# A change to a kernel

A Trainium2 kernel in raw Bass. Each change is traced through the code before it is run; then its result is given, and at the end why.

## The inputs

From the reference program:

~~~python
kernel_name = 'mk_xattn_ffn_d4_seqx_r8_7b8e86'
~~~

The reference program's inputs, by name, type and shape:

~~~text
x: float32 [16, 128, 128]
ctx_1024: float32 [16, 128, 128]
mask_Bx1xSxS2_bf0: bool [16, 1, 128, 128]
L0_xattn_Wq: float32 [128, 512]
L0_xattn_Wk: float32 [128, 512]
L0_xattn_Wv: float32 [128, 512]
L0_xattn_Wo: float32 [512, 128]
L0_xattn_bo: float32 [128]
L0_ffn_gate_w: float32 [8, 128]
L0_ffn_wg: float32 [8, 64, 128]
L0_ffn_wu: float32 [8, 64, 128]
L0_ffn_wd: float32 [8, 128, 64]
L0_ffn_sg: float32 [64, 128]
L0_ffn_su: float32 [64, 128]
L0_ffn_sd: float32 [128, 64]
L1_xattn_wq: float32 [128, 128]
L1_xattn_bq: float32 [128]
L1_xattn_wk: float32 [128, 128]
L1_xattn_bk: float32 [128]
L1_xattn_wv: float32 [128, 128]
L1_xattn_bv: float32 [128]
L1_ffn_gate_w: float32 [512, 128]
L1_ffn_up_w: float32 [512, 128]
L1_ffn_down_w: float32 [128, 512]
L1_ffn_s_in: float32 [1]
L1_ffn_s_in_down: float32 [1]
L2_xattn_w_q: float32 [128, 128]
L2_xattn_b_q: float32 [128]
L2_xattn_w_k: float32 [128, 128]
L2_xattn_b_k: float32 [128]
L2_xattn_w_v: float32 [128, 128]
L2_xattn_b_v: float32 [128]
L2_xattn_w_o: float32 [128, 128]
L2_xattn_b_o: float32 [128]
L2_ffn_weight: float32 [128, 128]
L2_ffn_bias: float32 [128]
L3_xattn_Wq: float32 [8, 128, 16]
L3_xattn_bq: float32 [8, 16]
L3_xattn_Wk: float32 [8, 128, 16]
L3_xattn_bk: float32 [8, 16]
L3_xattn_Wv: float32 [8, 128, 16]
L3_xattn_bv: float32 [8, 16]
L3_xattn_Wo: float32 [128, 128]
L3_ffn_w1: float32 [512, 128]
L3_ffn_b1: float32 [512]
L3_ffn_w2: float32 [128, 512]
L3_ffn_b2: float32 [128]
~~~

## The kernel

This version passes the check below. Parts that the changes do not touch are left out, as marked.

~~~python
from contextlib import ExitStack
import concourse.bass as bass
from concourse import mybir
F32 = mybir.dt.float32
BF16 = mybir.dt.bfloat16
U8 = mybir.dt.uint8
U32 = mybir.dt.uint32
ALU = mybir.AluOpType
ACT = mybir.ActivationFunctionType
AX = mybir.AxisListType
B = 16
T = 128
D = 128
P = 128
SLOTS = 4
LN_EPS = 1e-5
H0, D0 = 8, 64
H1, D1 = 16, 8
H3, D3 = 8, 16
E0, F0 = 8, 64
F1 = 512
UNIT = 4
BLK = 16
FP4_MAX, FP8_MAX = 6.0, 448.0
MASKED = 2.0 ** 100
# ... lines 26 to 28 left out
EXPONENT = 0x7F800000
TIES_UP = 1.0 + 2.0 ** -22
TERMS = ((0, 3), (1, 2), (2, 1))
# ... lines 32 to 36 left out
        if name not in self.made:
            self.made[name] = self.make(f"{self.prefix}_{name}")
        return self.made[name]
def build_kernel(nc, a, out, scratch_q, scratch_k, stop=8):
    ctx = ExitStack()
    with ctx:
        def sb(name, shape, dt=F32):
            return ctx.enter_context(nc.sbuf_tensor(name, shape, dt))
        def sem(name):
            return ctx.enter_context(nc.semaphore(name))
        bank = [ctx.enter_context(nc.psum_tensor(f"bank{i}", [P, 512], F32)) for i in range(8)]
# ... lines 48 to 62 left out
        bias_cols = keep("bias_cols", a["bias_cols"], [P, 6], group=loads)
# ... lines 64 to 97 left out
        xn_t = sb("xn_t", [P, SLOTS, T])
# ... lines 99 to 103 left out
        q_parts = sb("q_parts", [P, SLOTS, 3, T], BF16)
        resid = sb("resid", [P, SLOTS, 3, T])
        q_stack = sb("q_stack", [P, SLOTS, H1, T], BF16)
        k_stack = sb("k_stack", [P, SLOTS, H1, T], BF16)
# ... lines 108 to 116 left out
        v3_slot = k_parts[:, :, :, :, :].rearrange("p s l j k -> p (s l j k)")[:, 0:SLOTS * 512].bitcast(F32)
        v3_slot = v3_slot.rearrange("p (s u j e) -> p s u j e", s=SLOTS, u=2, j=UNIT)
# ... lines 119 to 132 left out
        HID, Y = slice(0, F1), slice(F1, W4)
# ... lines 134 to 139 left out
        GROUP = 4
# ... lines 141 to 147 left out
        in_k = k_stack[:, :, :, :].rearrange("p s h k -> p (s h k)").bitcast(F32)
        in_q = q_stack[:, :, :, :].rearrange("p s h k -> p (s h k)").bitcast(F32)
        WQ, NQ = 3 * F1, 3 * F1 // BLK
# ... lines 151 to 160 left out
        def on(k, s):
            return 0 <= k - s < B
        def wait(eng, s, value):
            if isinstance(value, int) and value <= 0:
                return
            eng.wait_ge(s, value)
        def pipeline(eng, step, last):
            for t in range(SLOTS):
                step(t, t, 0)
            with eng.Fori(0, B // SLOTS - 1) as i:
                for j in range(SLOTS):
                    step(i * SLOTS + (SLOTS + j), SLOTS + j, i + 1)
            for t in range(B, B + last):
                step(t, t, t // SLOTS)
        loaded, loaded_later = sem("loaded"), sem("loaded_later")
        ln_var, ln_rstd = sem("ln_var"), sem("ln_rstd")
        x_done = sem("x_done")
        n_loads, n_later = len(loads), len(later)
# ... lines 179 to 183 left out
        prep = sems("prep", "ones bf stats all scales quant tr_ps tr zero")
        S = [sems(f"l{i}", "q_ps q_h q_r parts s mx sh shT_ps shT "
                           "st p v av ot oq_ps att attT_ps attT o_ps") for i in range(4)]
        ln = sems("ln", "xn xnT_ps xnT")
        L0x = sems("l0x", "k_ps k v_ps v vv_ps vv kk_ps kk_h kk_r kk_parts")
        F = [sems(f"f{i}", "xn yT_ps yT g_ps u_ps s_ps sg h hh hT_ps hT hs o_ps "
# ... lines 190 to 192 left out
        def blocks(ap, n):
            return ap.rearrange("p (n b) -> p n b", b=BLK)
        def per_block(ap, n):
            return ap.rearrange("p (n o) -> p n o", o=1).to_broadcast([P, n, BLK])
# ... lines 197 to 200 left out
        def held(eng, name, s, value):
            if isinstance(value, int) and value <= 0:
                return
            eng.wait_ge(s, value)
            eng.sem_inc(gate[name], 1)
        Q_SAVES = len(TERMS)
        K_SAVES = 3 * len(TERMS)
        PER_SEQ = 16 * 2
# ... lines 209 to 211 left out
            return 16 * (B // SLOTS) + PER_SEQ * (B // SLOTS) * (layer - 1) + PER_SEQ * (c + 1)
        def q_saved_count(layer, c):
            return 16 * Q_SAVES * ((B // SLOTS) * (layer - 1) + c + 1)
        def cyc(c, k, d):
            return c + (k - d) // SLOTS - k // SLOTS
        block = ctx.enter_context(nc.Block())
        @block.sync
        def _(sp):
# ... lines 220 to 239 left out
            for s in range(SLOTS):
                sp.wait_ge(k_saved[s], K_SAVES * 16 * B // SLOTS)
            for layer in range(1, 4):
                if stop <= 2 * layer:
                    break
                H, d = (H1, D1) if layer < 3 else (H3, D3)
                sm = S[layer]
                if layer == 1:
# ... lines 248 to 268 left out
                                 scratch_q[s].rearrange("j (d h) k -> (j d) h k", h=H)
                                 ).then_inc(slot_loaded[s], 16)
                pipeline(sp, stacks, 0)
            sp.wait_ge(x_done, B * stop)
            sp.dma_start(out.rearrange("b t d -> t b d"), x_sb[:, :, :]).then_inc(loaded, 16)
            sp.wait_ge(loaded, 16 * (n_loads + 1))
        @block.tensor
        def _(pe):
# ... lines 277 to 362 left out
                    last = mm(bank[4][32 * j:32 * j + w, cols], v, probs[:, (s * U + u) % 4, j * T:(j + 1) * T],
                              start=layer < 3, stop=True, skip_group_check=True)
                last.then_inc(sm["av"], 1)
            def attention(layer):
                sm = S[layer]
                U = (H0 if layer in (0, 3) else H1) // UNIT
                wq = None if layer == 0 else proj[:, layer - 1, :]
                def step(t, k, c):
                    sA, sM, sP, sD = (k % SLOTS), (k - 2) % SLOTS, (k - 3) % SLOTS, (k - 4) % SLOTS
                    def turn_xn():
                        pe.wait_ge(ln["xn"], layer * B + t + 1)
                        if layer:
                            dst = bank[6]
                        else:
                            dst = bank[7]
                            if on(k, 4):
# ... lines 379 to 382 left out
                    def query():
                        pe.wait_ge(ln["xnT"], layer * B + t + 1)
                        wait(pe, sm["q_r"], t)
                        mm(bank[6][:, 0:T], wq, xn_t[:, sA, :], start=True, stop=True).then_inc(sm["q_ps"], 1)
                    def M(u):
                        n = (t - 2) * U + u
                        if u == 0 and layer:
# ... lines 390 to 410 left out
                    def AV(u):
                        values(sm, layer, U, (t - 3) * U + u, sP, u, t - 3)
# ... lines 413 to 522 left out
                        if A: query()
                        if Do: out_project()
                        if Po: AV(1)
                pipeline(pe, step, 4)
            def ffn1():
                f = F[1]
                def step(t, k, c):
                    s1, s3 = (k - 1) % SLOTS, (k - 3) % SLOTS
                    gb, ub = bank[2 + 2 * (s1 % 2)], bank[3 + 2 * (s1 % 2)]
                    if on(k, 1) or on(k, 3):
                        pe.wait_ge(f["hh"], t)
                    if on(k, 1):
                        tr(bank_bf[0][:, 0:P], dst4[:, s1, Y], ident_bf[:, :]).then_inc(f["yT_ps"], 1)
                    if on(k, 3):
                        for j in range(4):
                            last = tr(bank_bf[6][:, j * P:(j + 1) * P], dst4[:, s1, j * P:(j + 1) * P], ident_bf[:, :])
                        last.then_inc(f["hT_ps"], 1)
                    if on(k, 1):
                        pe.wait_ge(f["yT"], t)
                        wait(pe, f["h"], t - 2)
                        mm(gb[:, :], yq_t[:, s1, :], wgu1_q[:, 0, :], start=True, stop=True).then_inc(f["g_ps"], 1)
                        mm(ub[:, :], yq_t[:, s1, :], wgu1_q[:, 1, :], start=True, stop=True).then_inc(f["u_ps"], 1)
                    if on(k, 3):
                        pe.wait_ge(f["hT"], t - 2)
                        wait(pe, x_done, 3 * B + t - 3)
                        for j in range(4):
                            last = mm(bank[7][:, 128:256], hq_t[:, s3, j * P:(j + 1) * P], wd1_q[:, j, :],
                                      start=j == 0, stop=j == 3)
                        last.then_inc(f["o_ps"], 1)
                pipeline(pe, step, 4)
            def ffn0():
                f = F[0]
                def step(t, k, c):
                    s0, s1, s3 = k % SLOTS, (k - 1) % SLOTS, (k - 3) % SLOTS
# ... lines 557 to 584 left out
                            last = mm(o, att_t[:, s3, j * P:(j + 1) * P], wd0[:, j, :], start=False,
                                      stop=j == 3, skip_group_check=True)
                        last.then_inc(f["o_ps"], 1)
                pipeline(pe, step, 4)
            def ffn2():
                f = F[2]
                def products(g):
                    pe.wait_ge(f["yT"], g + 1)
                    wait(pe, x_done, 5 * B + (g - 1) * GROUP)
                    for j in range(GROUP):
                        last = mm(bank[6 + g % 2][:, j * D:(j + 1) * D], yt8[:, g, j * T:(j + 1) * T], w2_q[:, :],
                                  start=True, stop=True)
                    last.then_inc(f["o_ps"], 1)
                for g in range(B // GROUP):
                    pe.wait_ge(f["xn"], g + 1)
                    wait(pe, f["yT"], g - 1)
                    for j in range(GROUP):
                        last = tr(bank_bf[g % 2][:, j * P:(j + 1) * P], yq8[:, g, j * D:(j + 1) * D], ident_bf[:, :])
                    last.then_inc(f["yT_ps"], 1)
                    if g:
                        products(g - 1)
                products(B // GROUP - 1)
            def ffn3():
                f = F[3]
                def step(t, k, c):
                    s1, s3 = (k - 1) % SLOTS, (k - 3) % SLOTS
                    if on(k, 1):
                        pe.wait_ge(f["xn"], t)
                        tr(bank_bf[0][:, 0:P], yq[:, s1, :], ident_bf[:, :]).then_inc(f["yT_ps"], 1)
                    if on(k, 3):
                        pe.wait_ge(f["hh"], t - 2)
                        for j in range(4):
                            last = tr(bank_bf[6][:, j * P:(j + 1) * P], hq[:, s3, j * P:(j + 1) * P], ident_bf[:, :])
                        last.then_inc(f["hT_ps"], 1)
                    if on(k, 1):
                        pe.wait_ge(f["yT"], t)
                        wait(pe, f["h"], t - 2)
                        mm(bank[2 + s1 % 2][:, :], yq_t[:, s1, :], w31_q[:, :], start=True, stop=True
                           ).then_inc(f["g_ps"], 1)
                    if on(k, 3):
                        pe.wait_ge(f["hT"], t - 2)
                        wait(pe, x_done, 7 * B + t - 3)
                        for j in range(4):
                            last = mm(bank[7][:, 128:256], hq_t[:, s3, j * P:(j + 1) * P], w32_q[:, j, :],
                                      start=j == 0, stop=j == 3)
                        last.then_inc(f["o_ps"], 1)
                pipeline(pe, step, 4)
            ffn = (ffn0, ffn1, ffn2, ffn3)
            attention(0)
            pe.wait_ge(loaded_later, 16 * n_later)
            turn_weights()
            for half in range(1, stop):
                ffn[half // 2]() if half % 2 else attention(half // 2)
        @block.scalar
        def _(act):
            activation = nc.scalar.activation
            act.wait_ge(loaded, 16 * n_loads)
            def turned_weights():
                for g in range(3):
                    act.wait_ge(prep["tr_ps"], g + 1)
                    dst = wd1_q[:, :, :].rearrange("p c n -> p (c n)") if g == 2 else wgu1_q[:, g, :]
                    activation(dst, bank_bf[0][:, 0:F1], ACT.Copy).then_inc(prep["tr"], 1)
            def attention(layer):
                sm = S[layer]
                U = (H0 if layer in (0, 3) else H1) // UNIT
                d = {0: D0, 1: D1, 2: D1, 3: D3}[layer]
                def step(t, k, c):
# ... lines 652 to 669 left out
                    def xn_turned():
                        if on(k, 0):
                            wait(act, sm["q_ps"], t - 3)
                            act.wait_ge(ln["xnT_ps"], layer * B + t + 1)
                            activation(xn_t[:, sA, :], bank[6 if layer else 7][:, 0:T], ACT.Copy).then_inc(ln["xnT"], 1)
                    def query():
                        if not on(k, 0):
                            return
                        if layer == 0:
                            wait(act, sm["st"], (t - 3) * U)
                            act.wait_ge(sm["q_ps"], t + 1)
                            activation(q0[:, sA, 0:512], bank[7][:, :], ACT.Copy).then_inc(sm["q_h"], 1)
                            return
                        if layer > 1 or not isinstance(c, int) or c > 0:
                            act.wait_ge(q_saved[sA], q_saved_count(layer, c) - 16 * Q_SAVES)
                        act.wait_ge(sm["q_ps"], t + 1)
                        activation(q_parts[:, sA, 0, :], bank[6][:, 0:T], ACT.Identity,
                                   bias=bias_cols[:, layer - 1:layer]).then_inc(sm["q_h"], 1)
                    if layer and on(k, 4):
                        act.wait_ge(sm["av"], (t - 3) * U)
# ... lines 690 to 712 left out
                        act.wait_ge(L0x["v_ps"], t + 1)
                        activation(v0[:, sA, :, 0:D0], bank[7][:, :].rearrange("p (h d) -> p h d", h=H0), ACT.Copy
                                   ).then_inc(L0x["v"], 1)
                pipeline(act, step, 4)
            def ffn1():
                f = F[1]
                def step(t, k, c):
                    s1, s3 = (k - 1) % SLOTS, (k - 3) % SLOTS
                    gb = bank[2 + 2 * (s1 % 2)]
                    if on(k, 1):
                        act.wait_ge(f["yT_ps"], t)
                        activation(yq_t[:, s1, :], bank_bf[0][:, 0:P], ACT.Copy).then_inc(f["yT"], 1)
                    if on(k, 3):
                        act.wait_ge(f["hT_ps"], t - 2)
                        activation(hq_t[:, s3, :], bank_bf[6][:, 0:F1], ACT.Copy).then_inc(f["hT"], 1)
                    if on(k, 1):
                        act.wait_ge(f["g_ps"], t)
                        activation(gated[:, s1, 0:F1], gb[:, :], ACT.Silu, scale=w_scale[:, 5:6]
                                   ).then_inc(f["sg"], 1)
                pipeline(act, step, 4)
            def ffn0():
                f = F[0]
                def step(t, k, c):
                    s0, s1, s3 = k % SLOTS, (k - 1) % SLOTS, (k - 3) % SLOTS
                    if on(k, 3):
                        act.wait_ge(f["hT_ps"], t - 2)
                        activation(att_t[:, s3, :], bank[6][:, :], ACT.Copy).then_inc(f["hT"], 1)
                    if on(k, 1):
                        act.wait_ge(f["g_ps"], t)
                        activation(gated[:, s1, 0:F1], bank[2 + 2 * (s1 % 2)][:, :], ACT.Silu)
                        act.wait_ge(f["e"], 2 * t - 1)
                        activation(gated[:, s1, F1:F1 + F0], from_x[:, s1, 8:8 + F0], ACT.Silu).then_inc(f["sg"], 1)
                    if on(k, 0):
                        act.wait_ge(f["yT_ps"], t + 1)
                        wait(act, f["u_ps"], t - 3)
                        activation(xn_t[:, s0, :], bank[0][:, 0:P], ACT.Copy).then_inc(f["yT"], 1)
                pipeline(act, step, 4)
            def ffn2():
                f = F[2]
                for g in range(B // GROUP):
                    act.wait_ge(f["yT_ps"], g + 1)
                    activation(yt8[:, g, :], bank_bf[g % 2][:, 0:GROUP * T], ACT.Copy).then_inc(f["yT"], 1)
            def ffn3():
                f = F[3]
                def step(t, k, c):
                    s1, s2, s3 = (k - 1) % SLOTS, (k - 2) % SLOTS, (k - 3) % SLOTS
                    if on(k, 1):
                        act.wait_ge(f["yT_ps"], t)
                        activation(yq_t[:, s1, :], bank_bf[0][:, 0:P], ACT.Copy).then_inc(f["yT"], 1)
                    if on(k, 3):
                        act.wait_ge(f["hT_ps"], t - 2)
                        activation(hq_t[:, s3, :], bank_bf[6][:, 0:F1], ACT.Copy).then_inc(f["hT"], 1)
                    if on(k, 2):
                        act.wait_ge(f["h"], t - 1)
                        activation(hid[:, s2, 0:F1], gated[:, s2, 0:F1], ACT.Gelu)
                        act.drain()
                        activation(gated[:, s2, 0:F1], hid[:, s2, 0:F1], ACT.Square,
                                   accum_out=stats[:, s2, 12:13]).then_inc(f["sg"], 1)
                pipeline(act, step, 4)
            ffn = (ffn0, ffn1, ffn2, ffn3)
            attention(0)
            turned_weights()
            for half in range(1, stop):
                ffn[half // 2]() if half % 2 else attention(half // 2)
        @block.gpsimd
        def _(pool):
            tt = nc.gpsimd.tensor_tensor
# ... lines 780 to 795 left out
            def rstd(half, t, k):
                s = k % SLOTS
                pool.wait_ge(ln_var, B * half + t + 1)
                tt(stats[:, s, 9:10], stats[:, s, 8:9], half_neg[:, :], ALU.pow).then_inc(ln_rstd, 1)
            def attention(layer):
                sm = S[layer]
                U = (H0 if layer in (0, 3) else H1) // UNIT
                if layer == 1:
                    pool.wait_ge(L0x["vv"], 3 * B)
                    pool.wait_ge(prep["scales"], 1)
                    nc.gpsimd.memset(q_stack[:, :, :, :], 0.0)
                    nc.gpsimd.memset(k_stack[:, :, :, :], 0.0).then_inc(prep["zero"], 1)
                    pool.drain()
                if layer == 3:
                    nc.gpsimd.memset(v3_slot[:, :, :, :, D3:32], 0.0)
                    pool.drain()
                def step(t, k, c):
                    s = k % SLOTS
                    if on(k, 0):
                        rstd(2 * layer, t, k)
                    if layer:
                        held(pool, "pool", sm["av"], (t - 3) * U)
                        if layer == 2:
                            nc.gpsimd.tensor_copy(mask_bf[:, s, :], mask_u8[:, t, :])
                        if layer == 3:
                            cp = nc.gpsimd.tensor_copy(
                                v3_slot[:, s, :, :, 0:D3].rearrange("p u j e -> p (u j) e"),
                                v3[:, t, :].rearrange("p (h e) -> p h e", e=D3))
                        else:
                            cp = nc.gpsimd.tensor_copy(v_slot[:, s, :, :].rearrange("p h d -> p (h d)"),
                                                       (v1 if layer == 1 else v2)[:, t, :, :]
                                                       .rearrange("p h d -> p (h d)"))
                        cp.then_inc(sm["v"], 1)
                        held(pool, "pool", sm["q_r"], t + 1)
                        nc.gpsimd.tensor_copy(q_parts[:, s, 1, :], resid[:, s, 0, :])
                        pool.drain()
                        tt(q_parts[:, s, 2, :], resid[:, s, 0, :], q_parts[:, s, 1, :], ALU.subtract
                           ).then_inc(sm["parts"], 1)
                    elif on(k, 1):
                        s = (k - 1) % SLOTS
                        held(pool, "pool", L0x["kk_r"], 3 * t)
                        nc.gpsimd.tensor_copy(k_parts[:, s, :, 1, :], resid[:, s, :, :])
                        pool.drain()
                        tt(k_parts[:, s, :, 2, :], resid[:, s, :, :], k_parts[:, s, :, 1, :], ALU.subtract
                           ).then_inc(L0x["kk_parts"], 1)
                    if layer == 0 and k == 2:
                        weight_stats()
                pipeline(pool, step, 0 if layer else 1)
            def ffn1():
                f = F[1]
                def step(t, k, c):
                    s0, s1 = k % SLOTS, (k - 1) % SLOTS
                    if on(k, 0):
                        rstd(3, t, k)
                    if 1 <= k < B + 3:
                        cols, _, n, (_, sc, _, _) = live4(k - 1, s1)
                        a_, b_ = a4[:, cols], b4[:, cols]
                        pool.wait_ge(f["hf"], t)
                        tt(a_, a_, b_, ALU.add)
                        pool.drain()
                        tt(a_, a_, b_, ALU.subtract)
                        pool.drain()
                        tt(blocks(dst4[:, s1, cols], n), blocks(a_, n), per_block(sc, n), ALU.mult
                           ).then_inc(f["hh"], 1)
                        pool.drain()
                    if k < B + 2:
                        cols, _, n, (_, _, _, rs) = live4(k, s0)
                        pool.wait_ge(f["e"], t + 1)
                        tt(blocks(a4[:, cols], n), blocks(src4[:, k % 2, cols], n), per_block(rs, n), ALU.mult
                           ).then_inc(f["pw"], 1)
                pipeline(pool, step, 4)
            def ffn0():
                f = F[0]
                def step(t, k, c):
                    s1, s2 = (k - 1) % SLOTS, (k - 2) % SLOTS
                    if on(k, 0):
                        rstd(1, t, k)
                    if on(k, 1):
                        pool.wait_ge(f["e"], 2 * t)
                        tt(small[:, s1, 2, 0:E0], euler[:, :], small[:, s1, 1, 0:E0], ALU.pow).then_inc(f["pw"], 1)
                    if on(k, 2):
                        pool.wait_ge(f["h"], 2 * (t - 1))
                        experts = hid[:, s2, 0:F1].rearrange("p (e f) -> p e f", e=E0)
                        tt(experts, experts,
                           small[:, s2, 8, 0:E0].rearrange("p (e o) -> p e o", o=1).to_broadcast([P, E0, F0]),
                           ALU.mult).then_inc(f["hh"], 1)
                pipeline(pool, step, 4)
            def ffn2():
                for g in range(B // GROUP):
                    pool.wait_ge(ln_var, 5 * B + (g + 1) * GROUP)
                    tt(stats8[:, g * GROUP:(g + 1) * GROUP, 9], stats8[:, g * GROUP:(g + 1) * GROUP, 8],
                       half_neg[:, 0:1].to_broadcast([P, GROUP]), ALU.pow).then_inc(ln_rstd, GROUP)
                pool.wait_ge(S2L["amax"], 1)
                nc.gpsimd.partition_all_reduce(w_scale[:, 12:13], w_scale[:, 11:12], P,
                                               bass.bass_isa.ReduceOp.max).then_inc(S2L["all"], 1)
            def ffn3():
                f = F[3]
                def step(t, k, c):
                    s0, s2 = k % SLOTS, (k - 2) % SLOTS
                    def col(s, i):
                        return stats[:, s, i:i + 1]
                    if on(k, 0):
                        rstd(7, t, k)
                        pool.drain()
                        tt(col(s0, 10), col(s0, 7), col(s0, 9), ALU.mult)
                        pool.drain()
                        tt(col(s0, 10), col(s0, 10), col(s0, 9), ALU.mult)
                        pool.drain()
                        tt(col(s0, 10), col(s0, 10), rms_eps[:, :], ALU.add)
                        pool.drain()
                        tt(col(s0, 11), col(s0, 10), half_neg[:, :], ALU.pow).then_inc(f["fx"], 1)
                    if on(k, 2):
                        pool.wait_ge(f["sg"], t - 1)
                        tt(col(s2, 13), col(s2, 12), inv_f1[:, :], ALU.mult)
                        pool.drain()
                        tt(col(s2, 13), col(s2, 13), rms_eps[:, :], ALU.add)
                        pool.drain()
                        tt(col(s2, 14), col(s2, 13), half_neg[:, :], ALU.pow).then_inc(f["pw"], 1)
                pipeline(pool, step, 4)
            ffn = (ffn0, ffn1, ffn2, ffn3)
            for half in range(stop):
                ffn[half // 2]() if half % 2 else attention(half // 2)
        @block.vector
        def _(dve):
            ts, tt, stt = nc.vector.tensor_scalar, nc.vector.tensor_tensor, nc.vector.scalar_tensor_tensor
# ... lines 921 to 1039 left out
            def normalize(half, t, k, dst):
                s = k % SLOTS
                dve.wait_ge(ln_rstd, B * half + t + 1)
                return ts(dst, x_sb[:, t, :], stats[:, s, 6:7], stats[:, s, 9:10], ALU.subtract, ALU.mult)
            def residual(t4, psum, s, scale=None, half=0):
                x = x_sb[:, t4, :]
                if scale is None:
                    tt(x, psum, x, ALU.add).then_inc(x_done, 1)
                else:
                    stt(x, psum, scale, x, ALU.mult, ALU.add).then_inc(x_done, 1)
            def scaled_residual(b, psum, scale, bias):
                x = x_sb[:, b, :]
                stt(x, psum, scale, x, ALU.mult, ALU.add)
                drain()
                tt(x, x, bias_rows[:, bias, :], ALU.add).then_inc(x_done, 1)
            def attention(layer):
                sm = S[layer]
                H = H0 if layer in (0, 3) else H1
                U = H // UNIT
                def step(t, k, c):
# ... lines 1060 to 1067 left out
                    def xn_ready():
                        if on(k, 0):
                            wait(dve, ln["xnT_ps"], layer * B + t - 3)
                            normalize(2 * layer, t, k, xn[:, sA, :]).then_inc(ln["xn"], 1)
                    def q_rest():
                        if on(k, 0) and layer:
                            wait(dve, sm["parts"], t - 3)
                            dve.wait_ge(sm["q_h"], t + 1)
                            stt(resid[:, sA, 0, :], bank[6][:, 0:T], bias_cols[:, layer - 1:layer],
                                q_parts[:, sA, 0, :], ALU.add, ALU.subtract).then_inc(sm["q_r"], 1)
                    def shifts():
                        if on(k, 2):
# ... lines 1080 to 1111 left out
                    def out():
                        if on(k, 4) and layer != 1:
                            dve.wait_ge(sm["o_ps"], t - 3)
                            residual(t - 4, bank[5 if layer else 7][:, 0:D], sD)
# ... lines 1116 to 1172 left out
                        xn_ready()
                        q_rest()
                        out()
                pipeline(dve, step, 4)
                if layer == 0:
                    drain()
                    dve.sem_inc(prep["quant"], 1)
            def ffn1():
                f = F[1]
                gs, gs_up = gs4[:, 0, :], gs4[:, 1, :]
                for i, cols in ((0, slice(F1 // BLK, N4)), (1, slice(0, F1 // BLK))):
                    for j, factor in ((0, 1.0), (1, TIES_UP)):
                        ts(gs4[:, j, cols], w_scale[:, i:i + 1].to_broadcast([P, cols.stop - cols.start]), factor, None,
                           ALU.mult)
                def step(t, k, c):
                    s0, s1, s2, s4 = k % SLOTS, (k - 1) % SLOTS, (k - 2) % SLOTS, (k - 4) % SLOTS
                    src = src4[:, k % 2, :]
                    if on(k, 0):
                        ln_stats(3, t, k)
                    if 1 <= k < B + 3:
                        dve.wait_ge(f["pw"], t)
                        cols = live4(k - 1, s1)[0]
                        binades(a4[:, cols], b4[:, cols]).then_inc(f["hf"], 1)
                    if on(k, 2):
                        ub = bank[3 + 2 * (s2 % 2)]
                        dve.wait_ge(f["sg"], t - 1)
                        dve.wait_ge(f["u_ps"], t - 1)
                        stt(src[:, HID], ub[:, :], w_scale[:, 6:7], gated[:, s2, 0:F1], ALU.mult, ALU.mult
                            ).then_inc(f["h"], 1)
                    if on(k, 0):
                        normalize(3, t, k, src[:, Y])
                    if k < B + 2:
                        drain()
                        cols, bs, n, tiles = live4(k, s0)
                        block_scales(src[:, cols], n, tiles, gs[:, bs], gs_up[:, bs]).then_inc(f["e"], 1)
                    if on(k, 4):
                        held(dve, "dve", f["o_ps"], t - 3)
                        residual(t - 4, bank[7][:, 128:256], s4, w_scale[:, 7:8])
                pipeline(dve, step, 4)
            def ffn0():
                f = F[0]
                def step(t, k, c):
                    s0, s1, s2, s3, s4 = [(k - i) % SLOTS for i in range(5)]
# ... lines 1216 to 1263 left out
                           ).then_inc(f["h"], 1)
                        tt(hid[:, s2, F1:F1 + F0], gated[:, s2, F1:F1 + F0], from_x[:, s2, 72:136], ALU.mult
                           ).then_inc(f["h"], 1)
                pipeline(dve, step, 4)
            def ffn2():
                f = F[2]
                groups = B // GROUP
                def seqs(g):
                    return slice(g * GROUP, (g + 1) * GROUP)
# ... lines 1273 to 1289 left out
                def quantized(g):
                    quantize8(flat(y2[:, seqs(g), :]), yq8[:, g, :], w_scale[:, 12:13]).then_inc(f["xn"], 1)
# ... lines 1292 to 1315 left out
                    if g + 1 < groups:
                        quantized(g + 1)
                    residuals(g)
            def ffn3():
                f = F[3]
                def step(t, k, c):
                    s0, s1, s2, s3, s4 = [(k - i) % SLOTS for i in range(5)]
# ... lines 1323 to 1362 left out
                        normalize(7, t, k, xn[:, s0, :])
                        drain()
                        reduce(small[:, s0, 1, 2:3], xn[:, s0, :], AX.X, ALU.max, apply_absolute_value=True)
                pipeline(dve, step, 4)
            ffn = (ffn0, ffn1, ffn2, ffn3)
            dve.wait_ge(prep["ones"], 1)
            prepare()
            for half in range(stop):
                ffn[half // 2]() if half % 2 else attention(half // 2)
def kernel(stop=8, **inputs):
    import numpy as np
    import concourse.bacc as bacc
    from concourse import mybir as mb
# ... lines 1376 to 1410 left out
    t["c_iota8"] = np.tile(np.arange(E0, dtype=np.float32), (P, 1))
    pick = lambda h: np.tile(np.repeat(np.eye(h, dtype=np.float32), T, 1), (2, 1))
# ... lines 1413 to 1415 left out
    arrays, aps = {}, {}
    for n, v in t.items():
        v = np.ascontiguousarray(v)
        arrays[f"in_{n}"] = v
        aps[n] = nc.dram_tensor(f"in_{n}", v.shape, mb.dt.from_np(v.dtype), kind="ExternalInput").ap()
    out = nc.dram_tensor("out_x", (B, T, D), F32, kind="ExternalOutput").ap()
    scratch_q = nc.dram_tensor("scratch_q", (SLOTS, 6, P, T), BF16, kind="Internal").ap()
    scratch_k = nc.dram_tensor("scratch_k", (3, B, 6, P, T), BF16, kind="Internal").ap()
    build_kernel(nc, aps, out, scratch_q, scratch_k, stop)
    return run(nc, [arrays], core_ids=[0]).results[0]["out_x"]
~~~

## The check

Each version is built for the chip and then run in the instruction-level simulator with its race detector on. The run must end, and the outputs must be finite and agree with the reference within bounds. A version can fail by a data race, a semaphore race, a deadlock, NaN or inf, wrong values, a read of memory that it has not written, or a refusal by the build. The simulator fills memory that was never written with NaN and refuses most reads of bytes that still belong to an earlier tile.

## Change 1, to the kernel above

~~~diff
--- before.py
+++ after.py
@@ -13,6 +13,7 @@
 D = 128
 P = 128
 SLOTS = 4
+EARLY = 2
 LN_EPS = 1e-5
 H0, D0 = 8, 64
 H1, D1 = 16, 8
@@ -37,7 +38,7 @@
         if name not in self.made:
             self.made[name] = self.make(f"{self.prefix}_{name}")
         return self.made[name]
-def build_kernel(nc, a, out, scratch_q, scratch_k, stop=8):
+def build_kernel(nc, a, out, scratch_q, scratch_k):
     ctx = ExitStack()
     with ctx:
         def sb(name, shape, dt=F32):
@@ -164,14 +165,16 @@
             if isinstance(value, int) and value <= 0:
                 return
             eng.wait_ge(s, value)
-        def pipeline(eng, step, last):
-            for t in range(SLOTS):
+        def pipeline(eng, step, last, first=0, early=None):
+            for t in range(first, SLOTS):
                 step(t, t, 0)
             with eng.Fori(0, B // SLOTS - 1) as i:
                 for j in range(SLOTS):
                     step(i * SLOTS + (SLOTS + j), SLOTS + j, i + 1)
             for t in range(B, B + last):
                 step(t, t, t // SLOTS)
+                if early and t - B < EARLY:
+                    early(t - B, t - B, 0)
         loaded, loaded_later = sem("loaded"), sem("loaded_later")
         ln_var, ln_rstd = sem("ln_var"), sem("ln_rstd")
         x_done = sem("x_done")
@@ -212,6 +215,8 @@
             return 16 * (B // SLOTS) + PER_SEQ * (B // SLOTS) * (layer - 1) + PER_SEQ * (c + 1)
         def q_saved_count(layer, c):
             return 16 * Q_SAVES * ((B // SLOTS) * (layer - 1) + c + 1)
+        def q_bank(k):
+            return bank[2] if k < EARLY else bank[6]
         def cyc(c, k, d):
             return c + (k - d) // SLOTS - k // SLOTS
         block = ctx.enter_context(nc.Block())
@@ -240,8 +245,6 @@
             for s in range(SLOTS):
                 sp.wait_ge(k_saved[s], K_SAVES * 16 * B // SLOTS)
             for layer in range(1, 4):
-                if stop <= 2 * layer:
-                    break
                 H, d = (H1, D1) if layer < 3 else (H3, D3)
                 sm = S[layer]
                 if layer == 1:
@@ -269,7 +272,7 @@
                                  scratch_q[s].rearrange("j (d h) k -> (j d) h k", h=H)
                                  ).then_inc(slot_loaded[s], 16)
                 pipeline(sp, stacks, 0)
-            sp.wait_ge(x_done, B * stop)
+            sp.wait_ge(x_done, B * 8)
             sp.dma_start(out.rearrange("b t d -> t b d"), x_sb[:, :, :]).then_inc(loaded, 16)
             sp.wait_ge(loaded, 16 * (n_loads + 1))
         @block.tensor
@@ -363,7 +366,7 @@
                     last = mm(bank[4][32 * j:32 * j + w, cols], v, probs[:, (s * U + u) % 4, j * T:(j + 1) * T],
                               start=layer < 3, stop=True, skip_group_check=True)
                 last.then_inc(sm["av"], 1)
-            def attention(layer):
+            def attention_step(layer):
                 sm = S[layer]
                 U = (H0 if layer in (0, 3) else H1) // UNIT
                 wq = None if layer == 0 else proj[:, layer - 1, :]
@@ -372,7 +375,9 @@
                     def turn_xn():
                         pe.wait_ge(ln["xn"], layer * B + t + 1)
                         if layer:
-                            dst = bank[6]
+                            dst = q_bank(k)
+                            if k == 0 and layer < 3:
+                                pe.wait_ge(F[layer - 1]["h"], 2 * (B - 1) if layer == 1 else B - 1)
                         else:
                             dst = bank[7]
                             if on(k, 4):
@@ -383,7 +388,7 @@
                     def query():
                         pe.wait_ge(ln["xnT"], layer * B + t + 1)
                         wait(pe, sm["q_r"], t)
-                        mm(bank[6][:, 0:T], wq, xn_t[:, sA, :], start=True, stop=True).then_inc(sm["q_ps"], 1)
+                        mm(q_bank(k)[:, 0:T], wq, xn_t[:, sA, :], start=True, stop=True).then_inc(sm["q_ps"], 1)
                     def M(u):
                         n = (t - 2) * U + u
                         if u == 0 and layer:
@@ -523,8 +528,8 @@
                         if A: query()
                         if Do: out_project()
                         if Po: AV(1)
-                pipeline(pe, step, 4)
-            def ffn1():
+                return step
+            def ffn1(early):
                 f = F[1]
                 def step(t, k, c):
                     s1, s3 = (k - 1) % SLOTS, (k - 3) % SLOTS
@@ -549,8 +554,8 @@
                             last = mm(bank[7][:, 128:256], hq_t[:, s3, j * P:(j + 1) * P], wd1_q[:, j, :],
                                       start=j == 0, stop=j == 3)
                         last.then_inc(f["o_ps"], 1)
-                pipeline(pe, step, 4)
-            def ffn0():
+                pipeline(pe, step, 4, early=early)
+            def ffn0(early):
                 f = F[0]
                 def step(t, k, c):
                     s0, s1, s3 = k % SLOTS, (k - 1) % SLOTS, (k - 3) % SLOTS
@@ -585,8 +590,8 @@
                             last = mm(o, att_t[:, s3, j * P:(j + 1) * P], wd0[:, j, :], start=False,
                                       stop=j == 3, skip_group_check=True)
                         last.then_inc(f["o_ps"], 1)
-                pipeline(pe, step, 4)
-            def ffn2():
+                pipeline(pe, step, 4, early=early)
+            def ffn2(early):
                 f = F[2]
                 def products(g):
                     pe.wait_ge(f["yT"], g + 1)
@@ -603,8 +608,10 @@
                     last.then_inc(f["yT_ps"], 1)
                     if g:
                         products(g - 1)
+                    if 0 <= g - 2 < EARLY:
+                        early(g - 2, g - 2, 0)
                 products(B // GROUP - 1)
-            def ffn3():
+            def ffn3(early):
                 f = F[3]
                 def step(t, k, c):
                     s1, s3 = (k - 1) % SLOTS, (k - 3) % SLOTS
@@ -628,13 +635,19 @@
                             last = mm(bank[7][:, 128:256], hq_t[:, s3, j * P:(j + 1) * P], w32_q[:, j, :],
                                       start=j == 0, stop=j == 3)
                         last.then_inc(f["o_ps"], 1)
-                pipeline(pe, step, 4)
+                pipeline(pe, step, 4, early=early)
             ffn = (ffn0, ffn1, ffn2, ffn3)
+            def attention(layer):
+                pipeline(pe, attention_step(layer), 4, first=EARLY if layer else 0)
+            def half_layers():
+                for layer in range(1, 4):
+                    ffn[layer - 1](attention_step(layer))
+                    attention(layer)
+                ffn[3](None)
             attention(0)
             pe.wait_ge(loaded_later, 16 * n_later)
             turn_weights()
-            for half in range(1, stop):
-                ffn[half // 2]() if half % 2 else attention(half // 2)
+            half_layers()
         @block.scalar
         def _(act):
             activation = nc.scalar.activation
@@ -644,7 +657,7 @@
                     act.wait_ge(prep["tr_ps"], g + 1)
                     dst = wd1_q[:, :, :].rearrange("p c n -> p (c n)") if g == 2 else wgu1_q[:, g, :]
                     activation(dst, bank_bf[0][:, 0:F1], ACT.Copy).then_inc(prep["tr"], 1)
-            def attention(layer):
+            def attention_step(layer):
                 sm = S[layer]
                 U = (H0 if layer in (0, 3) else H1) // UNIT
                 d = {0: D0, 1: D1, 2: D1, 3: D3}[layer]
@@ -671,7 +684,9 @@
                         if on(k, 0):
                             wait(act, sm["q_ps"], t - 3)
                             act.wait_ge(ln["xnT_ps"], layer * B + t + 1)
-                            activation(xn_t[:, sA, :], bank[6 if layer else 7][:, 0:T], ACT.Copy).then_inc(ln["xnT"], 1)
+                            if layer == 1 and k == 0:
+                                act.wait_ge(F[0]["u_ps"], B)
+                            activation(xn_t[:, sA, :], (q_bank(k) if layer else bank[7])[:, 0:T], ACT.Copy).then_inc(ln["xnT"], 1)
                     def query():
                         if not on(k, 0):
                             return
@@ -683,7 +698,7 @@
                         if layer > 1 or not isinstance(c, int) or c > 0:
                             act.wait_ge(q_saved[sA], q_saved_count(layer, c) - 16 * Q_SAVES)
                         act.wait_ge(sm["q_ps"], t + 1)
-                        activation(q_parts[:, sA, 0, :], bank[6][:, 0:T], ACT.Identity,
+                        activation(q_parts[:, sA, 0, :], q_bank(k)[:, 0:T], ACT.Identity,
                                    bias=bias_cols[:, layer - 1:layer]).then_inc(sm["q_h"], 1)
                     if layer and on(k, 4):
                         act.wait_ge(sm["av"], (t - 3) * U)
@@ -713,8 +728,8 @@
                         act.wait_ge(L0x["v_ps"], t + 1)
                         activation(v0[:, sA, :, 0:D0], bank[7][:, :].rearrange("p (h d) -> p h d", h=H0), ACT.Copy
                                    ).then_inc(L0x["v"], 1)
-                pipeline(act, step, 4)
-            def ffn1():
+                return step
+            def ffn1(early):
                 f = F[1]
                 def step(t, k, c):
                     s1, s3 = (k - 1) % SLOTS, (k - 3) % SLOTS
@@ -729,8 +744,8 @@
                         act.wait_ge(f["g_ps"], t)
                         activation(gated[:, s1, 0:F1], gb[:, :], ACT.Silu, scale=w_scale[:, 5:6]
                                    ).then_inc(f["sg"], 1)
-                pipeline(act, step, 4)
-            def ffn0():
+                pipeline(act, step, 4, early=early)
+            def ffn0(early):
                 f = F[0]
                 def step(t, k, c):
                     s0, s1, s3 = k % SLOTS, (k - 1) % SLOTS, (k - 3) % SLOTS
@@ -746,13 +761,15 @@
                         act.wait_ge(f["yT_ps"], t + 1)
                         wait(act, f["u_ps"], t - 3)
                         activation(xn_t[:, s0, :], bank[0][:, 0:P], ACT.Copy).then_inc(f["yT"], 1)
-                pipeline(act, step, 4)
-            def ffn2():
+                pipeline(act, step, 4, early=early)
+            def ffn2(early):
                 f = F[2]
                 for g in range(B // GROUP):
                     act.wait_ge(f["yT_ps"], g + 1)
                     activation(yt8[:, g, :], bank_bf[g % 2][:, 0:GROUP * T], ACT.Copy).then_inc(f["yT"], 1)
-            def ffn3():
+                    if 0 <= g - 2 < EARLY:
+                        early(g - 2, g - 2, 0)
+            def ffn3(early):
                 f = F[3]
                 def step(t, k, c):
                     s1, s2, s3 = (k - 1) % SLOTS, (k - 2) % SLOTS, (k - 3) % SLOTS
@@ -768,12 +785,18 @@
                         act.drain()
                         activation(gated[:, s2, 0:F1], hid[:, s2, 0:F1], ACT.Square,
                                    accum_out=stats[:, s2, 12:13]).then_inc(f["sg"], 1)
-                pipeline(act, step, 4)
+                pipeline(act, step, 4, early=early)
             ffn = (ffn0, ffn1, ffn2, ffn3)
+            def attention(layer):
+                pipeline(act, attention_step(layer), 4, first=EARLY if layer else 0)
+            def half_layers():
+                for layer in range(1, 4):
+                    ffn[layer - 1](attention_step(layer))
+                    attention(layer)
+                ffn[3](None)
             attention(0)
             turned_weights()
-            for half in range(1, stop):
-                ffn[half // 2]() if half % 2 else attention(half // 2)
+            half_layers()
         @block.gpsimd
         def _(pool):
             tt = nc.gpsimd.tensor_tensor
@@ -797,22 +820,16 @@
                 s = k % SLOTS
                 pool.wait_ge(ln_var, B * half + t + 1)
                 tt(stats[:, s, 9:10], stats[:, s, 8:9], half_neg[:, :], ALU.pow).then_inc(ln_rstd, 1)
-            def attention(layer):
+            def attention_step(layer):
                 sm = S[layer]
                 U = (H0 if layer in (0, 3) else H1) // UNIT
-                if layer == 1:
-                    pool.wait_ge(L0x["vv"], 3 * B)
-                    pool.wait_ge(prep["scales"], 1)
-                    nc.gpsimd.memset(q_stack[:, :, :, :], 0.0)
-                    nc.gpsimd.memset(k_stack[:, :, :, :], 0.0).then_inc(prep["zero"], 1)
-                    pool.drain()
-                if layer == 3:
-                    nc.gpsimd.memset(v3_slot[:, :, :, :, D3:32], 0.0)
-                    pool.drain()
                 def step(t, k, c):
                     s = k % SLOTS
                     if on(k, 0):
                         rstd(2 * layer, t, k)
+                    if layer == 3 and k == 0:
+                        nc.gpsimd.memset(v3_slot[:, :, :, :, D3:32], 0.0)
+                        pool.drain()
                     if layer:
                         held(pool, "pool", sm["av"], (t - 3) * U)
                         if layer == 2:
@@ -840,8 +857,8 @@
                            ).then_inc(L0x["kk_parts"], 1)
                     if layer == 0 and k == 2:
                         weight_stats()
-                pipeline(pool, step, 0 if layer else 1)
-            def ffn1():
+                return step
+            def ffn1(early):
                 f = F[1]
                 def step(t, k, c):
                     s0, s1 = k % SLOTS, (k - 1) % SLOTS
@@ -863,8 +880,8 @@
                         pool.wait_ge(f["e"], t + 1)
                         tt(blocks(a4[:, cols], n), blocks(src4[:, k % 2, cols], n), per_block(rs, n), ALU.mult
                            ).then_inc(f["pw"], 1)
-                pipeline(pool, step, 4)
-            def ffn0():
+                pipeline(pool, step, 4, early=early)
+            def ffn0(early):
                 f = F[0]
                 def step(t, k, c):
                     s1, s2 = (k - 1) % SLOTS, (k - 2) % SLOTS
@@ -879,8 +896,8 @@
                         tt(experts, experts,
                            small[:, s2, 8, 0:E0].rearrange("p (e o) -> p e o", o=1).to_broadcast([P, E0, F0]),
                            ALU.mult).then_inc(f["hh"], 1)
-                pipeline(pool, step, 4)
-            def ffn2():
+                pipeline(pool, step, 4, early=early)
+            def ffn2(early):
                 for g in range(B // GROUP):
                     pool.wait_ge(ln_var, 5 * B + (g + 1) * GROUP)
                     tt(stats8[:, g * GROUP:(g + 1) * GROUP, 9], stats8[:, g * GROUP:(g + 1) * GROUP, 8],
@@ -888,7 +905,9 @@
                 pool.wait_ge(S2L["amax"], 1)
                 nc.gpsimd.partition_all_reduce(w_scale[:, 12:13], w_scale[:, 11:12], P,
                                                bass.bass_isa.ReduceOp.max).then_inc(S2L["all"], 1)
-            def ffn3():
+                for t in range(EARLY):
+                    early(t, t, 0)
+            def ffn3(early):
                 f = F[3]
                 def step(t, k, c):
                     s0, s2 = k % SLOTS, (k - 2) % SLOTS
@@ -911,10 +930,22 @@
                         tt(col(s2, 13), col(s2, 13), rms_eps[:, :], ALU.add)
                         pool.drain()
                         tt(col(s2, 14), col(s2, 13), half_neg[:, :], ALU.pow).then_inc(f["pw"], 1)
-                pipeline(pool, step, 4)
+                pipeline(pool, step, 4, early=early)
             ffn = (ffn0, ffn1, ffn2, ffn3)
-            for half in range(stop):
-                ffn[half // 2]() if half % 2 else attention(half // 2)
+            def attention(layer):
+                pipeline(pool, attention_step(layer), 0, first=EARLY if layer else 0)
+            def half_layers():
+                for layer in range(1, 4):
+                    ffn[layer - 1](attention_step(layer))
+                    attention(layer)
+                ffn[3](None)
+            pipeline(pool, attention_step(0), 1)
+            pool.wait_ge(L0x["vv"], 3 * B)
+            pool.wait_ge(prep["scales"], 1)
+            nc.gpsimd.memset(in_q, 0.0)
+            nc.gpsimd.memset(in_k, 0.0).then_inc(prep["zero"], 1)
+            pool.drain()
+            half_layers()
         @block.vector
         def _(dve):
             ts, tt, stt = nc.vector.tensor_scalar, nc.vector.tensor_tensor, nc.vector.scalar_tensor_tensor
@@ -1052,7 +1083,7 @@
                 stt(x, psum, scale, x, ALU.mult, ALU.add)
                 drain()
                 tt(x, x, bias_rows[:, bias, :], ALU.add).then_inc(x_done, 1)
-            def attention(layer):
+            def attention_step(layer):
                 sm = S[layer]
                 H = H0 if layer in (0, 3) else H1
                 U = H // UNIT
@@ -1068,12 +1099,14 @@
                     def xn_ready():
                         if on(k, 0):
                             wait(dve, ln["xnT_ps"], layer * B + t - 3)
+                            if layer == 1 and k == 0:
+                                dve.wait_ge(F[0]["yT_ps"], B)
                             normalize(2 * layer, t, k, xn[:, sA, :]).then_inc(ln["xn"], 1)
                     def q_rest():
                         if on(k, 0) and layer:
                             wait(dve, sm["parts"], t - 3)
                             dve.wait_ge(sm["q_h"], t + 1)
-                            stt(resid[:, sA, 0, :], bank[6][:, 0:T], bias_cols[:, layer - 1:layer],
+                            stt(resid[:, sA, 0, :], q_bank(k)[:, 0:T], bias_cols[:, layer - 1:layer],
                                 q_parts[:, sA, 0, :], ALU.add, ALU.subtract).then_inc(sm["q_r"], 1)
                     def shifts():
                         if on(k, 2):
@@ -1173,11 +1206,8 @@
                         xn_ready()
                         q_rest()
                         out()
-                pipeline(dve, step, 4)
-                if layer == 0:
-                    drain()
-                    dve.sem_inc(prep["quant"], 1)
-            def ffn1():
+                return step
+            def ffn1(early):
                 f = F[1]
                 gs, gs_up = gs4[:, 0, :], gs4[:, 1, :]
                 for i, cols in ((0, slice(F1 // BLK, N4)), (1, slice(0, F1 // BLK))):
@@ -1208,8 +1238,8 @@
                     if on(k, 4):
                         held(dve, "dve", f["o_ps"], t - 3)
                         residual(t - 4, bank[7][:, 128:256], s4, w_scale[:, 7:8])
-                pipeline(dve, step, 4)
-            def ffn0():
+                pipeline(dve, step, 4, early=early)
+            def ffn0(early):
                 f = F[0]
                 def step(t, k, c):
                     s0, s1, s2, s3, s4 = [(k - i) % SLOTS for i in range(5)]
@@ -1264,8 +1294,8 @@
                            ).then_inc(f["h"], 1)
                         tt(hid[:, s2, F1:F1 + F0], gated[:, s2, F1:F1 + F0], from_x[:, s2, 72:136], ALU.mult
                            ).then_inc(f["h"], 1)
-                pipeline(dve, step, 4)
-            def ffn2():
+                pipeline(dve, step, 4, early=early)
+            def ffn2(early):
                 f = F[2]
                 groups = B // GROUP
                 def seqs(g):
@@ -1316,7 +1346,9 @@
                     if g + 1 < groups:
                         quantized(g + 1)
                     residuals(g)
-            def ffn3():
+                    if 0 <= g - 1 < EARLY:
+                        early(g - 1, g - 1, 0)
+            def ffn3(early):
                 f = F[3]
                 def step(t, k, c):
                     s0, s1, s2, s3, s4 = [(k - i) % SLOTS for i in range(5)]
@@ -1363,13 +1395,22 @@
                         normalize(7, t, k, xn[:, s0, :])
                         drain()
                         reduce(small[:, s0, 1, 2:3], xn[:, s0, :], AX.X, ALU.max, apply_absolute_value=True)
-                pipeline(dve, step, 4)
+                pipeline(dve, step, 4, early=early)
             ffn = (ffn0, ffn1, ffn2, ffn3)
             dve.wait_ge(prep["ones"], 1)
             prepare()
-            for half in range(stop):
-                ffn[half // 2]() if half % 2 else attention(half // 2)
-def kernel(stop=8, **inputs):
+            def attention(layer):
+                pipeline(dve, attention_step(layer), 4, first=EARLY if layer else 0)
+            def half_layers():
+                for layer in range(1, 4):
+                    ffn[layer - 1](attention_step(layer))
+                    attention(layer)
+                ffn[3](None)
+            attention(0)
+            drain()
+            dve.sem_inc(prep["quant"], 1)
+            half_layers()
+def kernel(**inputs):
     import numpy as np
     import concourse.bacc as bacc
     from concourse import mybir as mb
@@ -1421,5 +1462,5 @@
     out = nc.dram_tensor("out_x", (B, T, D), F32, kind="ExternalOutput").ap()
     scratch_q = nc.dram_tensor("scratch_q", (SLOTS, 6, P, T), BF16, kind="Internal").ap()
     scratch_k = nc.dram_tensor("scratch_k", (3, B, 6, P, T), BF16, kind="Internal").ap()
-    build_kernel(nc, aps, out, scratch_q, scratch_k, stop)
+    build_kernel(nc, aps, out, scratch_q, scratch_k)
     return run(nc, [arrays], core_ids=[0]).results[0]["out_x"]
~~~

### Trace

**Step 1. Hunks in order.**
- `EARLY = 2`. `stop` is removed, and the final wait becomes `x_done >= B * 8` = 128.
- `pipeline` gains `first` and `early`. Tail trips 16 and 17 are followed by `early(0,0,0)` and `early(1,1,0)`.
- `q_bank(k)`: bank 2 for k = 0, 1, otherwise bank 6.
- PE: `turn_xn` and `query` use `q_bank`. A new wait on `F[layer-1]["h"]` is 30 for layer 1 and 15 for layer 2. `ffn2` calls `early` at g = 2, 3.
- ACT: `xn_t` and `q_parts` are read out of `q_bank`. New wait `F[0]["u_ps"] >= 16`. `ffn2` calls `early` at g = 2, 3.
- Pool: the memsets of `q_stack`/`k_stack` move, as `in_q`/`in_k`, from the layer 1 attention to before `ffn0`. The `v3_slot` memset moves after `rstd` at k = 0. `early` ends `ffn2`.
- DVE: new wait `F[0]["yT_ps"] >= 16`. `resid` is computed from `q_bank`. `ffn2` calls `early` at g = 1, 2. The `prep["quant"]` increment moves to the caller.

**Step 2. Trip coverage.** The attention of layers 1 to 3 starts with `range(2, 4)`, then Fori 4..15, then its tail. With the early steps 0 and 1, each step runs once. Layer 0 uses `first=0`. Pool had tail 1 for layer 0 (`pipeline(pool, attention_step(0), 1)`) and 0 otherwise, as before. `ffn[3](None)` makes `if early` false. Order per engine is 0, ffn0, 1, ffn1, 2, ffn2, 3, ffn3. Totals still match, with x_done at 8 × 16 = 128.

**Step 3. Is bank 2 free in ffn0 when PE reaches early 0?** Gate banks are `2 + 2 * (s1 % 2)`. At t = 15, sequence 14 has s1 = 2, bank 2. At t = 16, sequence 15 has s1 = 3, bank 4. At t = 17 `on(17,1)` is false. The printed ffn0 DVE tail shows two `.then_inc(f["h"], 1)`, and Pool waits `2 * (t - 1)` for k-2. So 30 means sequences 0..14 are through, including the last bank 2 reader. In ffn1 `h` rises once per sequence, and 15 again covers sequence 14, whose `stt` needs `sg`, hence the Silu read of bank 2. Both close.

**Step 4. Can those waits deadlock?** ffn0: DVE makes h = 30 in trip 16 (k-2 = 14), before its own early 0. ffn1: `on(k,2)` at trip 16 gives 15. PE trip 16 of ffn1 needs `x_done >= 48 + 13`, made by DVE's residual in trip 16, which needs `o_ps >= 13`. PE sent that in trip 15. Then the early chain is DVE `xn`, PE `xnT_ps`, ACT `xnT`, PE `q_ps`, ACT `q_h`, DVE `q_r`, Pool `parts`. Pool's `rstd(2*layer,0,0)` waits for ln_var 32·layer+1, from DVE early 0. Pool trip 16 of ffn1 needs `e >= 17`, from DVE trip 16 (`k < B + 2`), ahead of DVE early 0. DVE trip 17 needs `pw >= 17`, from Pool trip 16. No printed wait points forward.

**Step 5. ffn2 by hand.** PE: tr0; tr1, prod0; tr2, prod1, early0; tr3, prod2, early1; prod3. DVE: g = 1 does quantized(2), residuals(1), early0; g = 2 does quantized(3), residuals(2), early1. tr2 needs xn 3, issued before DVE early0. prod1 gives o_ps 2 for residuals(1). tr3 needs xn 4, sent by DVE after early0, and PE early0 precedes tr3. prod2 waits x_done 5B+4, from residuals(0). ACT's early0 follows yT_ps 3, early1 follows 4. Pool early steps follow `S2L["amax"]`; the DVE line is not printed, but its consumer all-reduce scales `quantized`, so it comes earlier. There is no cycle. Bank 2 is not among ffn2's printed banks 0, 1, 6, 7, so the missing wait for layer 3 is explained; the attention 2 reads of bank 2 precede ffn2's DVE work through x_done.

**Step 6. Input freshness.** Early sequences 0 and 1 need x_sb from the previous half. DVE at ffn trip 16 has done residual 12 and at trip 17 residual 13. In ffn2, residuals(0) covers 0..3. Fresh.

**Step 7. Buffers `xn`, `xn_t`.** ffn0 uses them. DVE waits `F[0]["yT_ps"] >= 16`, PE's last transpose from trip 15, before writing `xn`. ACT waits `u_ps >= 16`, made by PE trip 16, before writing `xn_t`; ACT's own reuse rule there is `wait(act, f["u_ps"], t - 3)`. ffn1 uses `src4` and `yq_t`. For layer 2, `ln["xnT_ps"] >= 29` protects slot 0. Satisfied.

**Step 8. `q_parts`, `resid`.** ACT waits `q_saved >= q_saved_count(2,0) - 48` = 48·5 − 48 = 192, all layer 1 saves of that slot. The count is the same as before. The hidden aliases of `y2`, `yq8`, `a4` are not printed and are not guessed at.

**Step 9. Bank 2 between early 0 and 1, then bank 6.** `turn_xn` for k = 1 waits `xn >= layer*B + 2`, and DVE issues that after its step 0 `q_rest`, the last bank 2 reader. DVE is a strict FIFO, and the PSUM page asks that bank accesses of two engines be guarded by a semaphore; `xn` does that. At k = 2 bank 6 was last used by the ffn `hT` transposes, whose ACT read PE awaits (`hT >= 16` at trip 18). In ffn2, products(2) in bank 6 are read by residuals before xn 3. Whether `M` at k = 2 uses bank 2 is unprinted; xn 3 follows the `q_rest` of step 1, and `query` also waits `q_r >= 2`.

**Step 10. Stats slots.** `rstd` writes `stats[:, s, 9]` for slots 0 and 1. ffn0 and ffn1 read column 9 only through `normalize` at `on(k,0)`, finished at trip 15 on DVE. ln_var from DVE early 0 orders Pool after it.

**Step 11. The moved memsets.** They keep `L0x["vv"] >= 48` and `prep["scales"] >= 1`, but no longer follow Pool's ffn0, whose `ln_var >= 17` implied that DVE had left attention(0). Could layer 0 or weight work still use `q_stack`/`k_stack` after both? The views after `in_k`/`in_q`, `weight_scales` and the quantization before `prep["quant"]` are left out, as is `turn_weights`. The printed lines show no use past these waits. This remains open, the largest doubt. A float32 memset over an SBUF view is legal, and zero bytes agree for bf16. `prep["zero"]` is raised earlier, never later.

**Step 12. `v3_slot` memset.** It now follows ln_var 97 instead of preceding it, so it runs later relative to DVE than before. The `drain()` still separates it from the copy into columns 0:D3. Ordered.

**Step 13. Weighing.** Bank reuse, counts and engine order hold in the printed lines. The riskiest new access is the PE write of bank 2 inside the ffn tails, closed by `pe.wait_ge(F[layer - 1]["h"], ...)`. The early memset is the remaining exposure, a possible data race resting on unprinted lines. The forecast is a pass.

Verdict before the run: it passes the check (chance of passing: 64 in 100).

### Result

The version passed the check.

## Why change 1 passed

A near version deadlocked:

~~~text
DeadlockException: Deadlock detected!
simulate(): machine quiescent with 15 timeline(s) still parked — deadlock:
  Core 0: DVE waits for PE, PE waits for DVE.
  The program has branches, so an instruction said to be still to come may never run.
  Core 0: DVE is stuck at I-8816 (TensorScalarPtr, kernel.py:1325): f2_o_ps (Sem212) is 2 and must be >= 3. PE I-3777 (Matmult, kernel.py:600) would add 1, but comes 11 instructions after I-3763, where PE is stuck; 1 more instruction would add to it.
[cut]
~~~

From that version to this one:

~~~diff
--- before.py
+++ after.py
@@ -609,6 +609,6 @@
                     if g:
                         products(g - 1)
-                    if g >= B // GROUP - EARLY:
-                        early(g - (B // GROUP - EARLY), g - (B // GROUP - EARLY), 0)
+                    if 0 <= g - 2 < EARLY:
+                        early(g - 2, g - 2, 0)
                 products(B // GROUP - 1)
             def ffn3(early):
@@ -768,6 +768,6 @@
                     act.wait_ge(f["yT_ps"], g + 1)
                     activation(yt8[:, g, :], bank_bf[g % 2][:, 0:GROUP * T], ACT.Copy).then_inc(f["yT"], 1)
-                    if g >= B // GROUP - EARLY:
-                        early(g - (B // GROUP - EARLY), g - (B // GROUP - EARLY), 0)
+                    if 0 <= g - 2 < EARLY:
+                        early(g - 2, g - 2, 0)
             def ffn3(early):
                 f = F[3]
@@ -1347,6 +1347,6 @@
                         quantized(g + 1)
                     residuals(g)
-                    if g >= groups - EARLY:
-                        early(g - (groups - EARLY), g - (groups - EARLY), 0)
+                    if 0 <= g - 1 < EARLY:
+                        early(g - 1, g - 1, 0)
             def ffn3(early):
                 f = F[3]
~~~

The easiest place to break was `ffn2`, where PE, ACT and DVE run the same early steps among the groups, and not all after the same group. B // GROUP = 4 and EARLY = 2, so on PE and ACT both spellings fire at g = 2 and 3; those hunks change nothing. Only the DVE hunk moves: early steps come after `residuals(1)` and `residuals(2)` instead of `residuals(2)` and `residuals(3)`.

PE issues tr2, products(1), early 0, tr3, products(2), early 1. In the near version DVE enters `residuals(2)` before early 0 and needs `f["o_ps"]` at 3. PE has raised it to 2, through products(1), and sits in early 0, likely at `pe.wait_ge(ln["xn"], layer * B + t + 1)`, which only DVE's early 0 supplies. The message says this: DVE has 2 and needs 3, the Matmult that would add 1 comes 11 instructions after PE's stop, and one more adds later, which is products(3).

With `if 0 <= g - 1 < EARLY:`, DVE early 0 follows `residuals(1)`, which needs 2, and early 1 follows `residuals(2)`, which needs 3; products(2) precedes PE early 1. The rule, from code and message: engines run in order, so one must not wait, ahead of a shared step, for a value its partner makes after it, when the partner's part of that step waits for the first engine's part.

The trace in hindsight. The forecast was right. Step 5 decided it: it listed PE and DVE in `ffn2` group by group, matched products(1) to `residuals(1)` and put DVE's early 0 ahead of `residuals(2)`, the order the near version lacked; it did not spell out that products(2) supplies `residuals(2)`. Recounts agree: h waits 30 and 15, `x_done` 61 and 84, `q_saved` 192, `ln_var` 97.

Step 11 left the early `q_stack`/`k_stack` memset open; the passing run shows no race or wrong value from it, and settles nothing for a chip. Steps 5 (`S2L["amax"]`, attention 2's bank 2 reads), 7 (ffn0's PE increments), 9 (`M`) and 10 (ffn0's uses of column 9) lean on left-out lines.

To carry over. When steps of the next phase are interleaved into a group loop on several engines, write each engine's order side by side and check that no wait before a shared step needs an increment its partner issues after that step, where the partner's part of that step waits for the waiting engine's part. The same trip number on every engine is not enough when one engine's loop body lags another's by a group.
